# Pacing of the embedding-row gathers on the GPSIMD queue

A Trainium2 kernel in raw Bass, reviewed for correctness before it was run.

## The reference

~~~python
import numpy as np
import jax
import jax.numpy as jnp
def _softmax(x, axis=-1):
    return jax.nn.softmax(x, axis=axis)
def _gelu(x):
    return jax.nn.gelu(x, approximate=True)
def _silu(x):
    return jax.nn.silu(x)
def _sigmoid(x):
    return jax.nn.sigmoid(x)
def _layernorm(x, axis=-1, eps=1e-05):
    m = jnp.mean(x, axis=axis, keepdims=True)
    v = jnp.var(x, axis=axis, keepdims=True)
    return (x - m) / jnp.sqrt(v + eps)
def _scatter_add(tgt, idx, src, axis=0):
    return tgt.at[idx].add(src)
def _segment_sum(src, seg, n):
    return jax.ops.segment_sum(src, seg, n)
kernel_name = 'mk_dlrm_tower_d1_rec_r8_b34b01'
def setup_inputs(seed: int=0):
    np.random.seed(seed)
    _w = jnp.asarray
    def _rec_inputs():
        import jax
        import jax.numpy as jnp
        _tk = jax.random.key(seed)
        ids = jnp.stack([jax.random.randint(jax.random.fold_in(_tk, 200 + f), (2048,), 0, v, jnp.int32) for f, v in enumerate([1000, 1000, 1000, 125000, 12500, 12500, 12500, 1000, 12500, 12500, 1000, 125000, 125000, 12500, 12500, 1000, 1250, 12500, 1000, 1000, 1250, 1000, 1000, 1250, 1000, 1250])], axis=1)
        tbl_0 = 0.05 * jax.random.normal(jax.random.fold_in(_tk, 500 + 0), (1000, 64), jnp.float32)
        tbl_1 = 0.05 * jax.random.normal(jax.random.fold_in(_tk, 500 + 1), (1000, 64), jnp.float32)
        tbl_2 = 0.05 * jax.random.normal(jax.random.fold_in(_tk, 500 + 2), (1000, 64), jnp.float32)
        tbl_3 = 0.05 * jax.random.normal(jax.random.fold_in(_tk, 500 + 3), (125000, 64), jnp.float32)
        tbl_4 = 0.05 * jax.random.normal(jax.random.fold_in(_tk, 500 + 4), (12500, 64), jnp.float32)
        tbl_5 = 0.05 * jax.random.normal(jax.random.fold_in(_tk, 500 + 5), (12500, 64), jnp.float32)
        tbl_6 = 0.05 * jax.random.normal(jax.random.fold_in(_tk, 500 + 6), (12500, 64), jnp.float32)
        tbl_7 = 0.05 * jax.random.normal(jax.random.fold_in(_tk, 500 + 7), (1000, 64), jnp.float32)
        tbl_8 = 0.05 * jax.random.normal(jax.random.fold_in(_tk, 500 + 8), (12500, 64), jnp.float32)
        tbl_9 = 0.05 * jax.random.normal(jax.random.fold_in(_tk, 500 + 9), (12500, 64), jnp.float32)
        tbl_10 = 0.05 * jax.random.normal(jax.random.fold_in(_tk, 500 + 10), (1000, 64), jnp.float32)
        tbl_11 = 0.05 * jax.random.normal(jax.random.fold_in(_tk, 500 + 11), (125000, 64), jnp.float32)
        tbl_12 = 0.05 * jax.random.normal(jax.random.fold_in(_tk, 500 + 12), (125000, 64), jnp.float32)
        tbl_13 = 0.05 * jax.random.normal(jax.random.fold_in(_tk, 500 + 13), (12500, 64), jnp.float32)
        tbl_14 = 0.05 * jax.random.normal(jax.random.fold_in(_tk, 500 + 14), (12500, 64), jnp.float32)
        tbl_15 = 0.05 * jax.random.normal(jax.random.fold_in(_tk, 500 + 15), (1000, 64), jnp.float32)
        tbl_16 = 0.05 * jax.random.normal(jax.random.fold_in(_tk, 500 + 16), (1250, 64), jnp.float32)
        tbl_17 = 0.05 * jax.random.normal(jax.random.fold_in(_tk, 500 + 17), (12500, 64), jnp.float32)
        tbl_18 = 0.05 * jax.random.normal(jax.random.fold_in(_tk, 500 + 18), (1000, 64), jnp.float32)
        tbl_19 = 0.05 * jax.random.normal(jax.random.fold_in(_tk, 500 + 19), (1000, 64), jnp.float32)
        tbl_20 = 0.05 * jax.random.normal(jax.random.fold_in(_tk, 500 + 20), (1250, 64), jnp.float32)
        tbl_21 = 0.05 * jax.random.normal(jax.random.fold_in(_tk, 500 + 21), (1000, 64), jnp.float32)
        tbl_22 = 0.05 * jax.random.normal(jax.random.fold_in(_tk, 500 + 22), (1000, 64), jnp.float32)
        tbl_23 = 0.05 * jax.random.normal(jax.random.fold_in(_tk, 500 + 23), (1250, 64), jnp.float32)
        tbl_24 = 0.05 * jax.random.normal(jax.random.fold_in(_tk, 500 + 24), (1000, 64), jnp.float32)
        tbl_25 = 0.05 * jax.random.normal(jax.random.fold_in(_tk, 500 + 25), (1250, 64), jnp.float32)
        _rk = jax.random.fold_in(_tk, 7)
        r_dense_t = 7.22013e-05 + 1.00017 * jax.random.normal(jax.random.fold_in(_rk, 101), (2048, 256), jnp.float32)
        W_top1 = 0.0360844 * jax.random.normal(jax.random.fold_in(_tk, 801), (768, 512), jnp.float32)
        W_top2 = 0.0441942 * jax.random.normal(jax.random.fold_in(_tk, 802), (512, 256), jnp.float32)
        W_top3 = 0.0625 * jax.random.normal(jax.random.fold_in(_tk, 803), (256, 1), jnp.float32)
        b_top1 = jnp.zeros((512,), jnp.float32)
        b_top2 = jnp.zeros((256,), jnp.float32)
        return (r_dense_t, ids, tbl_0, tbl_1, tbl_2, tbl_3, tbl_4, tbl_5, tbl_6, tbl_7, tbl_8, tbl_9, tbl_10, tbl_11, tbl_12, tbl_13, tbl_14, tbl_15, tbl_16, tbl_17, tbl_18, tbl_19, tbl_20, tbl_21, tbl_22, tbl_23, tbl_24, tbl_25, W_top1, b_top1, W_top2, b_top2, W_top3)
    r_dense_t, ids, tbl_0, tbl_1, tbl_2, tbl_3, tbl_4, tbl_5, tbl_6, tbl_7, tbl_8, tbl_9, tbl_10, tbl_11, tbl_12, tbl_13, tbl_14, tbl_15, tbl_16, tbl_17, tbl_18, tbl_19, tbl_20, tbl_21, tbl_22, tbl_23, tbl_24, tbl_25, W_top1, b_top1, W_top2, b_top2, W_top3 = _rec_inputs()
    def _L0_rec_setup():
        import jax, jax.numpy as jnp
        import numpy as np
        EPS = 1e-05
        NI = 33
        TRIL_I, TRIL_J = np.tril_indices(NI, k=-1)
        def layer_norm(x, g, b):
            m = jnp.mean(x, axis=-1, keepdims=True)
            v = jnp.mean(jnp.square(x - m), axis=-1, keepdims=True)
            return (x - m) * jax.lax.rsqrt(v + EPS) * g + b
        key = jax.random.key(seed)
        ks = jax.random.split(key, 8)
        B, D_DENSE, N_SP, D_SP = (4096, 256, 26, 64)
        E, PROJ, MAXD, NFLAT = (128, 32, 512, 528)
        dense_t = jax.random.normal(ks[0], (B, D_DENSE), dtype=jnp.float32)
        sparse_t = jax.random.normal(ks[1], (B, N_SP, D_SP), dtype=jnp.float32)
        Wd = jax.random.normal(ks[2], (E, D_DENSE), dtype=jnp.float32) / np.sqrt(D_DENSE)
        Ws = jax.random.normal(ks[3], (E, D_SP), dtype=jnp.float32) / np.sqrt(D_SP)
        Wsi = jax.random.normal(ks[4], (PROJ, N_SP), dtype=jnp.float32) / np.sqrt(N_SP)
        Wl = jax.random.normal(ks[5], (MAXD, NFLAT), dtype=jnp.float32) / np.sqrt(NFLAT)
        gd = jnp.ones((E,), jnp.float32)
        bd = jnp.zeros((E,), jnp.float32)
        gs = jnp.ones((E,), jnp.float32)
        bs = jnp.zeros((E,), jnp.float32)
        gsi = jnp.ones((PROJ,), jnp.float32)
        bsi = jnp.zeros((PROJ,), jnp.float32)
        gl = jnp.ones((MAXD,), jnp.float32)
        bl = jnp.zeros((MAXD,), jnp.float32)
        return {'dense_t': dense_t, 'sparse_t': sparse_t, 'Wd': Wd, 'gd': gd, 'bd': bd, 'Ws': Ws, 'gs': gs, 'bs': bs, 'Wsi': Wsi, 'gsi': gsi, 'bsi': bsi, 'Wl': Wl, 'gl': gl, 'bl': bl, 'dims_in_use': 384}
    _L0_rec_all = _L0_rec_setup()
    _L0_rec_in = {k: v for k, v in _L0_rec_all.items() if k in ('Wd', 'gd', 'bd', 'Ws', 'gs', 'bs', 'Wsi', 'gsi', 'bsi', 'Wl', 'gl', 'bl')}
    del _L0_rec_all
    return {'r_dense_t': r_dense_t, 'ids': ids, 'tbl_0': tbl_0, 'tbl_1': tbl_1, 'tbl_2': tbl_2, 'tbl_3': tbl_3, 'tbl_4': tbl_4, 'tbl_5': tbl_5, 'tbl_6': tbl_6, 'tbl_7': tbl_7, 'tbl_8': tbl_8, 'tbl_9': tbl_9, 'tbl_10': tbl_10, 'tbl_11': tbl_11, 'tbl_12': tbl_12, 'tbl_13': tbl_13, 'tbl_14': tbl_14, 'tbl_15': tbl_15, 'tbl_16': tbl_16, 'tbl_17': tbl_17, 'tbl_18': tbl_18, 'tbl_19': tbl_19, 'tbl_20': tbl_20, 'tbl_21': tbl_21, 'tbl_22': tbl_22, 'tbl_23': tbl_23, 'tbl_24': tbl_24, 'tbl_25': tbl_25, 'W_top1': W_top1, 'b_top1': b_top1, 'W_top2': W_top2, 'b_top2': b_top2, 'W_top3': W_top3, 'L0_rec_Wd': _L0_rec_in['Wd'], 'L0_rec_gd': _L0_rec_in['gd'], 'L0_rec_bd': _L0_rec_in['bd'], 'L0_rec_Ws': _L0_rec_in['Ws'], 'L0_rec_gs': _L0_rec_in['gs'], 'L0_rec_bs': _L0_rec_in['bs'], 'L0_rec_Wsi': _L0_rec_in['Wsi'], 'L0_rec_gsi': _L0_rec_in['gsi'], 'L0_rec_bsi': _L0_rec_in['bsi'], 'L0_rec_Wl': _L0_rec_in['Wl'], 'L0_rec_gl': _L0_rec_in['gl'], 'L0_rec_bl': _L0_rec_in['bl']}
def reference(r_dense_t, ids, tbl_0, tbl_1, tbl_2, tbl_3, tbl_4, tbl_5, tbl_6, tbl_7, tbl_8, tbl_9, tbl_10, tbl_11, tbl_12, tbl_13, tbl_14, tbl_15, tbl_16, tbl_17, tbl_18, tbl_19, tbl_20, tbl_21, tbl_22, tbl_23, tbl_24, tbl_25, W_top1, b_top1, W_top2, b_top2, W_top3, L0_rec_Wd, L0_rec_gd, L0_rec_bd, L0_rec_Ws, L0_rec_gs, L0_rec_bs, L0_rec_Wsi, L0_rec_gsi, L0_rec_bsi, L0_rec_Wl, L0_rec_gl, L0_rec_bl):
    import jax
    import jax.numpy as jnp
    def _L0_rec_ref(dense_t, sparse_t, Wd, gd, bd, Ws, gs, bs, Wsi, gsi, bsi, Wl, gl, bl, dims_in_use):
        import jax, jax.numpy as jnp
        import numpy as np
        EPS = 1e-05
        NI = 33
        TRIL_I, TRIL_J = np.tril_indices(NI, k=-1)
        def layer_norm(x, g, b):
            m = jnp.mean(x, axis=-1, keepdims=True)
            v = jnp.mean(jnp.square(x - m), axis=-1, keepdims=True)
            return (x - m) * jax.lax.rsqrt(v + EPS) * g + b
        x = layer_norm(dense_t @ Wd.T, gd, bd)
        y = layer_norm(jnp.einsum('bnd,ed->bne', sparse_t, Ws), gs, bs)
        y = jnp.einsum('bne,pn->bep', y, Wsi)
        y = layer_norm(y, gsi, bsi)
        y = jnp.swapaxes(y, 1, 2)
        T = jnp.concatenate([x[:, None, :], y], axis=1)
        Z = jnp.einsum('bnd,bmd->bnm', T, T)
        Zflat = Z[:, TRIL_I, TRIL_J]
        out = layer_norm(Zflat @ Wl.T, gl, bl)
        maxd = out.shape[-1]
        mask = (jnp.arange(maxd) < dims_in_use).astype(out.dtype)
        return out * mask
    e = jnp.stack([tbl_0[ids[:, 0]], tbl_1[ids[:, 1]], tbl_2[ids[:, 2]], tbl_3[ids[:, 3]], tbl_4[ids[:, 4]], tbl_5[ids[:, 5]], tbl_6[ids[:, 6]], tbl_7[ids[:, 7]], tbl_8[ids[:, 8]], tbl_9[ids[:, 9]], tbl_10[ids[:, 10]], tbl_11[ids[:, 11]], tbl_12[ids[:, 12]], tbl_13[ids[:, 13]], tbl_14[ids[:, 14]], tbl_15[ids[:, 15]], tbl_16[ids[:, 16]], tbl_17[ids[:, 17]], tbl_18[ids[:, 18]], tbl_19[ids[:, 19]], tbl_20[ids[:, 20]], tbl_21[ids[:, 21]], tbl_22[ids[:, 22]], tbl_23[ids[:, 23]], tbl_24[ids[:, 24]], tbl_25[ids[:, 25]]], axis=1)
    z = _L0_rec_ref(r_dense_t, e, L0_rec_Wd, L0_rec_gd, L0_rec_bd, L0_rec_Ws, L0_rec_gs, L0_rec_bs, L0_rec_Wsi, L0_rec_gsi, L0_rec_bsi, L0_rec_Wl, L0_rec_gl, L0_rec_bl, 384)
    z = z.reshape(z.shape[0], -1)
    h = jnp.concatenate([z, r_dense_t], axis=1)
    h = jnp.maximum(h @ W_top1 + b_top1, 0.0)
    h = jnp.maximum(h @ W_top2 + b_top2, 0.0)
    y = h @ W_top3
    return y
_drawn_inputs = setup_inputs
def setup_inputs(seed=0):
    import zlib
    import numpy as np
    out = dict(_drawn_inputs(seed))
    spreads = {'b_top1': (0.0, 0.1),
     'b_top2': (0.0, 0.1),
     'L0_rec_gd': (1.0, 0.6),
     'L0_rec_bd': (0.0, 0.8),
     'L0_rec_gs': (1.0, 0.6),
     'L0_rec_bs': (0.0, 0.1),
     'L0_rec_gsi': (1.0, 0.2),
     'L0_rec_bsi': (0.0, 0.1),
     'L0_rec_gl': (1.0, 0.2),
     'L0_rec_bl': (0.0, 0.1)}
    factors = {}
    for name, (base, spread) in spreads.items():
        noise = np.random.default_rng([zlib.crc32(name.encode()), seed]).standard_normal(out[name].shape)
        drawn = base * np.exp(spread * noise) if base else spread * noise
        out[name] = jnp.asarray(drawn.astype(out[name].dtype))
    for name, factor in factors.items():
        out[name] = (out[name] * factor).astype(out[name].dtype)
    return out
~~~

## The kernel before

This version passed the check below.

Parts that the change does not touch are left out, as marked.

~~~python
from contextlib import ExitStack
import numpy as np
import concourse.bass as bass
from concourse import mybir
F32 = mybir.dt.float32
F32R = mybir.dt.float32r
I32 = mybir.dt.int32
ALU = mybir.AluOpType
ACT = mybir.ActivationFunctionType
AX = mybir.AxisListType.X
EPS = 1e-5
VOCAB = [1000, 1000, 1000, 125000, 12500, 12500, 12500, 1000, 12500, 12500, 1000, 125000, 125000,
         12500, 12500, 1000, 1250, 12500, 1000, 1000, 1250, 1000, 1000, 1250, 1000, 1250]
B = 2048
NF = len(VOCAB)
D = 64
E = 128
NP = 32
DD = 256
ML = 512
USED = 384
H1, H2 = 512, 256
SQ = 4
ROWS = SQ * NF
GU = 8
SU = SQ * GU
UB = 4
SB = UB * SU
GB = UB * GU
NB = B // SB
NG = B // SQ
SLOTS = NP + 2
KC = 5
NK = 18
ZROW = NP * SLOTS
PACK = 384
ZPAD = 3 + NP * (SLOTS + 1)
COL_SUM, COL_ONE, COL_ONES = 31, 63, 64
# ... lines 39 to 57 left out
def dlrm_kernel(nc, a):
    scratch = nc.dram_tensor("products", (NB, 128, GB, SLOTS), F32, kind="Internal").ap()
    with ExitStack() as ctx:
        def sb(name, shape, dt=F32):
            return ctx.enter_context(nc.sbuf_tensor(name, shape, dt))
        def pb(name):
            return ctx.enter_context(nc.psum_tensor(name, [128, 512], F32))
        def sem(name):
            return ctx.enter_context(nc.semaphore(name))
# ... lines 67 to 100 left out
        ids_f = sb("ids_f", [128, 4, ROWS])
        index = sb("index", [ROWS, NG + UB * GU], I32)
        index_now = sb("index_now", [ROWS, UB, GU], I32)
        rows = sb("rows", [ROWS, UB, GU, D])
        et = sb("et", [128, GU // 2, ROWS])
        prod = sb("prod", [ROWS, GU, D])
        var_e = sb("var_e", [ROWS, GU])
        var_g = sb("var_g", [ROWS, GU])
        sd_e = sb("sd_e", [ROWS, GU])
        rs_e = sb("rs_e", [ROWS, GU])
        rows_n = sb("rows_n", [ROWS, GU, D])
        ut = sb("ut", [D + 1, GU, SQ * NP])
        y_sq = sb("y_sq", [E, SU, NP])
        y_sum = sb("y_sum", [E, SU])
        y_sd = sb("y_sd", [E, SU])
        y_rs = sb("y_rs", [E, SU])
        feat = sb("feat", [E, UB, SU, SLOTS])
        zs = sb("zs", [128, 2, GU, SLOTS])
        dense_x = sb("dense_x", [128, DD])
        dt = sb("dt", [128, 2, 128])
        dt_all = sb("dt_all", [128, NB, 2, 128])
        x_stat = sb("x_stat", [128, 6])
        x_mv = sb("x_mv", [128, 2])
        x_sd = sb("x_sd", [128, 1])
        x_rs = sb("x_rs", [128, 1])
        x_hat = sb("x_hat", [128, E])
        x_g = sb("x_g", [128, E])
        x_full = sb("x_full", [128, E])
        zb = sb("zb", [128, ZPAD])
        zt_high = sb("zt_high", [128, KC, 128], F32R)
        zt_low = sb("zt_low", [128, KC, 128], F32R)
        l_stat = sb("l_stat", [128, 6])
        l_mv = sb("l_mv", [128, 2])
        l_sd = sb("l_sd", [128, 1])
        l_rs = sb("l_rs", [128, 1])
        z_hat = sb("z_hat", [128, USED])
        hz = sb("hz", [128, 3, 128])
        h1 = sb("h1", [128, 4, 128])
        h2 = sb("h2", [128, 2, 128])
        y_row = sb("y_row", [1, NB, GB, SQ])
        eps_col = sb("eps_col", [128, 1])
        p_t, p_q, p_u, p_z, p_a, p_b = (pb(n) for n in ("p_t", "p_q", "p_u", "p_z", "p_a", "p_b"))
        p_y = ctx.enter_context(nc.psum_tensor("p_y", [128, 1024], F32))
        skew = zb[:, 3:3 + NP * (SLOTS + 1)].rearrange("b (p k) -> b p k", k=SLOTS + 1)
        plain = zb[:, 0:ZROW].rearrange("b (p c) -> b p c", c=SLOTS)
        ids_in = sem("ids_in")
        eye_in = sem("eye_in")
        base_in = sem("base_in")
        first_in = sem("first_in")
        fold_in = sem("fold_in")
        w1z_in = sem("w1z_in")
        wl_in = sem("wl_in")
        x_weights_in = sem("x_weights_in")
        top_weights_in = sem("top_weights_in")
        ids_float = sem("ids_float")
        ids_turned = sem("ids_turned")
        wc_done = sem("wc_done")
        wc_ready = sem("wc_ready")
        wy_done = sem("wy_done")
        wsi_ready = sem("wsi_ready")
        u_const_done = sem("u_const_done")
        prepared = sem("prepared")
        units_ready = sem("units_ready")
        table_loaded = sem("table_loaded")
        bl_done = sem("bl_done")
        bl_ready = sem("bl_ready")
        fold_ready = sem("fold_ready")
        fold_done = sem("fold_done")
        wk_ready = sem("wk_ready")
        wk_summed = sem("wk_summed")
        wk_high_ready = sem("wk_high_ready")
        top_ready = sem("top_ready")
        gathered = [sem(f"gathered{j}") for j in range(UB)]
        index_ready = sem("index_ready")
        gather_begun = sem("gather_begun")
        et_put = sem("et_put")
        et_ready = sem("et_ready")
        q_done = sem("q_done")
        q_used = sem("q_used")
        var_summed = sem("var_summed")
        var_ready = sem("var_ready")
        sd_ready = sem("sd_ready")
        rs_ready = sem("rs_ready")
        rows_ready = sem("rows_ready")
        u_done = sem("u_done")
        ut_ready = sem("ut_ready")
        y_done = sem("y_done")
        sq_ready = sem("sq_ready")
        y_summed = sem("y_summed")
        y_sd_ready = sem("y_sd_ready")
        y_rs_ready = sem("y_rs_ready")
        y_ready = sem("y_ready")
        z_done = sem("z_done")
        zs_ready = sem("zs_ready")
        z_stored = [sem(f"z_stored{m}") for m in range(2)]
        dense_x_in = sem("dense_x_in")
        dt_put = sem("dt_put")
        dt_ready = sem("dt_ready")
        x_done = sem("x_done")
        x_chain = sem("x_chain")
        x_var_ready = sem("x_var_ready")
        x_sd_ready = sem("x_sd_ready")
        x_ready = sem("x_ready")
        xt_done = sem("xt_done")
        xt_ready = sem("xt_ready")
        zb_in = sem("zb_in")
        read_begun = sem("read_begun")
        sum_put = sem("sum_put")
        zt_done = sem("zt_done")
        zt_ready = sem("zt_ready")
        zt_low_ready = sem("zt_low_ready")
        pack_done = sem("pack_done")
        pack_ready = sem("pack_ready")
        l_done = sem("l_done")
        l_stat_ready = sem("l_stat_ready")
        l_var_ready = sem("l_var_ready")
        l_sd_ready = sem("l_sd_ready")
        l_rs_ready = sem("l_rs_ready")
        z_hat_ready = sem("z_hat_ready")
        hz_done = sem("hz_done")
        hz_ready = sem("hz_ready")
        h1_done = sem("h1_done")
        h1_ready = sem("h1_ready")
        h2_done = sem("h2_done")
        h2_ready = sem("h2_ready")
        out_done = sem("out_done")
        out_ready = sem("out_ready")
        out_stored = sem("out_stored")
        def after(eng, semaphore, count):
            if not isinstance(count, int) or count > 0:
                eng.wait_ge(semaphore, count)
        def stages(n):
            return n < NB, 1 <= n <= NB, 2 <= n
        def iterations(eng, body, peel=False):
            body(0, 0)
            body(1, 1)
            with eng.Fori(2, NB - 1 if peel else NB) as i:
                body(i, 2)
            if peel:
                body(NB - 1, NB - 1)
            body(NB, NB)
            body(NB + 1, NB + 1)
        def present(n, j):
            units, layer, _ = stages(n)
            return units, (layer if j < 1 else units), (layer if j < 2 else units)
        CUT = (2, 1)
        FOLD = ((0, 1), (2,), (3, 4))
        assert [c for chunks in FOLD for c in chunks] == list(range(KC))
        N_FIRST, N_X, N_TOP = 5, 3, 5
        block = ctx.enter_context(nc.Block())
        @block.sync
        def _(sp):
            sp.dma_start(ids[:], a["ids"].rearrange("(t g s) f -> g t (s f)", g=128, s=SQ)).then_inc(ids_in, 16)
            sp.dma_start(eye[:], a["eye"]).then_inc(eye_in, 16)
            sp.dma_start(row_base[:], a["row_base"]).then_inc(base_in, 16)
            sp.dma_start(ws[:], a["Ws"]).then_inc(first_in, 16)
            sp.dma_start(centre[:], a["centre"]).then_inc(first_in, 16)
            sp.dma_start(gs_bs[:], a["gs_bs"]).then_inc(first_in, 16)
            sp.dma_start(wsi[:], a["Wsi_blocks"]).then_inc(first_in, 16)
            sp.dma_start(last_one[:], a["last_one"]).then_inc(first_in, 16)
            sp.dma_start(pair_gb[:], a["pair_gb"]).then_inc(fold_in, 16)
            sp.dma_start(masks[:], a["masks"]).then_inc(fold_in, 16)
            sp.dma_start(w1z[:], a["W1"][0:USED, :].rearrange("(c p) m -> p c m", p=128)).then_inc(w1z_in, 16)
            sp.dma_start(gl_bl[:], a["gl_bl"]).then_inc(w1z_in, 16)
            sp.dma_start(wl[:], a["Wl_rows"].rearrange("(c p) m -> p c m", p=128)).then_inc(wl_in, 16)
            dense = a["dense"].rearrange("(n g s) d -> n s g d", g=GB, s=SQ)
            def load_dense(i):
                for s in range(SQ):
                    sp.dma_start(dense_x[32 * s:32 * s + 32, :], dense[i, s]).then_inc(dense_x_in, 16)
            def body(i, n):
                units, layer, top = stages(n)
                for j in range(UB):
                    if j == 2 and n < NB - 1:
                        sp.wait_ge(dt_put, i + 1)
                        load_dense(i + 1)
                    if present(n, j)[2]:
                        of, quarter = (i - 1 if j < 2 else i), (j - 2) % UB
                        sp.wait_ge(zs_ready, UB * i + j - 1)
                        sp.dma_start(scratch[of, :, GU * quarter:GU * quarter + GU, :],
                                     zs[:, j % 2]).then_inc(z_stored[j % 2], 16)
                    if j == 1 and layer:
                        for m in range(2):
                            sp.wait_ge(z_stored[m], 32 * i)
                        sp.sem_inc(read_begun, 1)
                        for s in range(SQ):
                            sp.dma_start(plain[32 * s:32 * s + 32],
                                         scratch[i - 1, 32 * s:32 * s + 32, :, :].rearrange("p g c -> g p c")
                                         ).then_inc(zb_in, 16)
            load_dense(0)
            sp.dma_start(wd[:], a["WdT"].rearrange("(c p) e -> p c e", p=128)).then_inc(x_weights_in, 16)
            sp.dma_start(gd_b[:], a["gd_rows"]).then_inc(x_weights_in, 16)
            sp.dma_start(bd_b[:], a["bd_rows"]).then_inc(x_weights_in, 16)
            sp.wait_ge(et_put, 1)
            sp.dma_start(b1[:], a["b1"]).then_inc(top_weights_in, 16)
            sp.dma_start(w1[:, 3:5, :], a["W1"][ML:ML + DD, :].rearrange("(c p) m -> p c m", p=128)
                         ).then_inc(top_weights_in, 16)
            sp.dma_start(w2[:], a["W2"].rearrange("(c p) m -> p c m", p=128)).then_inc(top_weights_in, 16)
            sp.dma_start(b2[:], a["b2"]).then_inc(top_weights_in, 16)
            sp.dma_start(w3[:], a["W3"]).then_inc(top_weights_in, 16)
            iterations(sp, body, peel=True)
            sp.wait_ge(out_ready, NB)
            sp.dma_start(a["out"].rearrange("(a b) c -> a (b c)", a=1),
                         y_row[:].rearrange("p n g s -> p (n g s)")).then_inc(out_stored, 16)
            sp.wait_ge(out_stored, 16)
        @block.gpsimd
        def _(pool):
            def body(i):
                for j in range(UB):
                    pool.wait_ge(index_ready, UB * i + j + 1)
                    pool.sem_inc(gather_begun, 1)
                    for g in range(GU):
                        pool.indirect_dma_start(
                            out=rows[:, j, g, :], out_offset=None, in_=a["table"],
                            in_offset=bass.IndirectOffsetOnAxis(ap=index_now[:, j, g:g + 1], axis=0),
                        ).then_inc(gathered[j], 16)
            body(0)
            with pool.Fori(1, NB) as i:
                body(i)
        @block.tensor
        def _(pe):
            pe.wait_ge(eye_in, 16)
            pe.wait_ge(ids_float, 1)
            nc.tensor.transpose(p_z[0:ROWS, 0:128], ids_f[:, 0, :], eye[:]).then_inc(ids_turned, 1)
            pe.wait_ge(ids_float, 2)
            for t in range(1, 4):
                last = nc.tensor.transpose(p_a[0:ROWS, 128 * t:128 * t + 128], ids_f[:, t, :], eye[:])
            last.then_inc(ids_turned, 1)
            pe.wait_ge(first_in, 16 * N_FIRST)
            nc.tensor.matmul(p_b[:, 0:D], centre[:], ws[:], start=True, stop=True).then_inc(wc_done, 1)
            pe.wait_ge(wc_ready, 2)
            nc.tensor.transpose(p_t[0:D + 1, 0:E], wc_gs[:], eye[:])
            nc.tensor.matmul(p_q[0:D, 0:D], wc[:], wc[:], start=True, stop=True)
            nc.tensor.matmul(p_q[D:2 * D, 0:D], wc[:], wc[:], start=True, stop=True).then_inc(wy_done, 1)
            pe.wait_ge(wsi_ready, 1)
            nc.tensor.matmul(p_u[0:D + 1, 0:SQ * NP], last_one[:], wsi_c[:].rearrange("r s p -> r (s p)"),
                             start=True, stop=True).then_inc(u_const_done, 1)
            pe.wait_ge(units_ready, 1)
            def body(i, n):
                units, layer, top = stages(n)
                for j in range(UB):
                    k = UB * i + j
                    now, lag1, lag2 = present(n, j)
                    if now:
                        pe.wait_ge(gathered[j], 16 * GU * (i + 1))
                        after(pe, et_ready, k)
                        for m in range(GU // 2):
                            last = nc.tensor.transpose(
                                p_t[:, ROWS * m:ROWS * m + ROWS],
                                rows[:, j, 2 * m:2 * m + 2, :].rearrange("r g d -> r (g d)"), eye[0:ROWS, 0:ROWS])
                        last.then_inc(et_put, 1)
                    if j == 0 and units:
                        after(pe, zt_low_ready, 2 * (i - 1))
                        pe.wait_ge(dense_x_in, 64 * (i + 1))
                        for c in range(2):
                            last = nc.tensor.transpose(p_a[:, 128 * c:128 * c + 128],
                                                       dense_x[:, 128 * c:128 * c + 128], eye[:])
                        last.then_inc(dt_put, 1)
                    if lag1:
                        pe.wait_ge(rows_ready, k)
                        after(pe, ut_ready, 2 * (k - 1))
                        for g in range(GU // 2):
                            for h in range(2):
                                last = nc.tensor.matmul(p_u[D * h:D * h + D, 128 * g:128 * g + 128],
                                                        rows_n[:, GU // 2 * h + g, :],
                                                        wsi_c[:].rearrange("r s p -> r (s p)"), start=True, stop=True)
                        last.then_inc(u_done, 1)
                    if now:
                        pe.wait_ge(et_ready, k + 1)
                        after(pe, q_used, k)
                        for m in range(GU // 2):
                            last = nc.tensor.matmul(p_q[0:ROWS, 128 * m:128 * m + 128], et[:, m, :], gram[:],
                                                    start=True, stop=True)
                        last.then_inc(q_done, 1)
                    if j == 0 and top:
                        pe.wait_ge(z_hat_ready, i - 1)
                        for c in range(3):
                            last = nc.tensor.transpose(p_b[:, 128 * c:128 * c + 128],
                                                       z_hat[:, 128 * c:128 * c + 128], eye[:])
                        last.then_inc(hz_done, 1)
                    if j == 2 and units:
                        pe.wait_ge(x_ready, i + 1)
                        nc.tensor.transpose(p_a[:, 128:256], x_full[:], eye[:]).then_inc(xt_done, 1)
                    if j == 3 and top:
                        pe.wait_ge(h2_ready, 2 * (i - 1))
                        for c in range(2):
                            last = nc.tensor.matmul(p_b[0:1, 256:384], w3[:, c:c + 1], h2[:, c, :],
                                                    start=c == 0, stop=c == 1)
                        last.then_inc(out_done, 1)
                    if j == 3 and layer:
                        if n == 1:
                            pe.wait_ge(wk_summed, 1)
                        pe.wait_ge(zb_in, 64 * i)
                        if units:
                            pe.wait_ge(xt_ready, i + 1)
                        for k4 in range(16):
                            q = k4 % 4
                            last = nc.tensor.matmul(p_a[32 * q:32 * q + 32, 32 * (k4 - q):32 * (k4 - q) + 128],
                                                    skew[:, :, k4], eye[:], start=True, stop=True)
                        last.then_inc(zt_done, 1)
                        pe.wait_ge(sum_put, i)
                        after(pe, out_ready, i - 1)
                        for q, products in enumerate((skew[:, :, 16], skew[:, :, 17], plain[:, :, 1], plain[:, :, 0])):
                            last = nc.tensor.matmul(p_b[32 * q:32 * q + 32, PACK:PACK + 128], products, eye[:],
                                                    start=True, stop=True)
                        last.then_inc(pack_done, 1)
                    if lag1:
                        after(pe, y_ready, k - 1)
                        for h in range(2):
                            pe.wait_ge(ut_ready, 2 * k - 1 + h)
                            last = nc.tensor.matmul(p_y[:, 512 * h:512 * h + 512], wy[:],
                                                    ut[:, 4 * h:4 * h + 4, :].rearrange("d g c -> d (g c)"),
                                                    start=True, stop=True)
                        last.then_inc(y_done, 1)
                    if j == 0 and units:
                        pe.wait_ge(dt_ready, 2 * (i + 1))
                        pe.wait_ge(x_weights_in, 16 * N_X)
                        for c in range(2):
                            last = nc.tensor.matmul(p_a[:, 0:E], dt[:, c, :], wd[:, c, :], start=c == 0, stop=c == 1)
                        last.then_inc(x_done, 1)
                    if lag2:
                        pe.wait_ge(y_ready, k - 1)
                        pe.wait_ge(xt_ready, i if j < 2 else i + 1)
                        if n == 0 and j == 2:
                            pe.wait_ge(bl_ready, 1)
                        after(pe, zs_ready, k - 2)
                        for g in range(GU):
                            for s in range(SQ):
                                f = feat[:, (j - 2) % UB, SQ * g + s, :]
                                last = nc.tensor.matmul(p_z[32 * s:32 * s + 32, SLOTS * g:SLOTS * g + SLOTS],
                                                        f[:, 2:SLOTS], f, start=True, stop=True)
                        last.then_inc(z_done, 1)
                    if n == 0 and j >= 1:
                        if j == 1:
                            pe.wait_ge(wl_in, 16)
                            pe.wait_ge(fold_ready, 1)
                        for c in FOLD[j - 1]:
                            last = nc.tensor.matmul(p_b[:], fold[:, c, :], wl[:, c, :], start=c == 0, stop=c == KC - 1)
                        if j == 3:
                            last.then_inc(fold_done, 1)
                    if n == 0 and j == 0:
                        pe.wait_ge(w1z_in, 32)
                        for m in range(4):
                            for c in range(3):
                                last = nc.tensor.matmul(p_z[:, m:m + 1], w1z[:, c, 128 * m:128 * m + 128],
                                                        gl_bl[:, 1, c:c + 1], start=c == 0, stop=c == 2)
                        last.then_inc(bl_done, 1)
                    if j == 0 and top:
                        pe.wait_ge(dt_ready, 2 * (i - 1))
                        pe.wait_ge(hz_ready, i - 1)
                        for m in range(CUT[n == NB]):
                            for c in range(5):
                                nc.tensor.matmul(p_b[:, 128 * m:128 * m + 128], w1[:, c, 128 * m:128 * m + 128],
                                                 hz[:, c, :] if c < 3 else dt_all[:, i - 2, c - 3, :],
                                                 start=c == 0, stop=c == 4)
                    if j == 1 and top:
                        for m in range(CUT[n == NB], 4):
                            for c in range(5):
                                last = nc.tensor.matmul(p_b[:, 128 * m:128 * m + 128],
                                                        w1[:, c, 128 * m:128 * m + 128],
                                                        hz[:, c, :] if c < 3 else dt_all[:, i - 2, c - 3, :],
                                                        start=c == 0, stop=c == 4)
                        last.then_inc(h1_done, 1)
                    if j == 2 and top:
                        pe.wait_ge(h1_ready, 4 * (i - 1))
                        for m in range(2):
                            for c in range(4):
                                last = nc.tensor.matmul(p_b[:, 128 * m:128 * m + 128],
                                                        w2[:, c, 128 * m:128 * m + 128], h1[:, c, :],
                                                        start=c == 0, stop=c == 3)
                        last.then_inc(h2_done, 1)
                    if j == 3 and layer:
                        pe.wait_ge(zt_ready, i)
                        pe.wait_ge(zt_low_ready, 2 * i - 1)
                        if n == 1:
                            pe.wait_ge(top_ready, 1)
                        for c in range(KC):
                            nc.tensor.matmul(p_b[:], zt_high[:, c, :], wk_low[:, c, :], start=c == 0, stop=False)
                        for c in range(KC):
                            nc.tensor.matmul(p_b[:], zt_high[:, c, :], wk_high[:, c, :], start=False, stop=False)
                        pe.wait_ge(zt_low_ready, 2 * i)
                        for c in range(KC):
                            last = nc.tensor.matmul(p_b[:], zt_low[:, c, :], wk_high[:, c, :], start=False,
                                                    stop=c == KC - 1)
                        last.then_inc(l_done, 1)
            iterations(pe, body)
        @block.scalar
        def _(act):
            act.wait_ge(units_ready, 1)
            nc.scalar.activation(x_sd[:], eps_col[:], ACT.Sqrt).then_inc(table_loaded, 1)
            act.wait_ge(table_loaded, 1)
            def body(i, n):
                units, layer, top = stages(n)
                for j in range(UB):
                    k = UB * i + j
                    now, lag1, lag2 = present(n, j)
                    if j == 3 and top:
                        act.wait_ge(h2_done, i - 1)
                        after(act, out_done, i - 2)
                        for m in range(2):
                            nc.scalar.activation(h2[:, m, :], p_b[:, 128 * m:128 * m + 128], ACT.Relu,
                                                 bias=b2[:, m:m + 1]).then_inc(h2_ready, 1)
                    if now:
                        act.wait_ge(et_put, k + 1)
                        after(act, q_done, k)
                        nc.scalar.copy(et[:].rearrange("d m r -> d (m r)"), p_t[:, 0:ROWS * GU // 2]).then_inc(et_ready, 1)
                    if j == 0 and top:
                        act.wait_ge(l_var_ready, i - 1)
                        nc.scalar.activation(l_sd[:], l_mv[:, 1:2], ACT.Sqrt, bias=eps_col[:]).then_inc(l_sd_ready, 1)
                    if lag1:
                        act.wait_ge(u_done, k)
                        after(act, y_done, k - 1)
                        for h in range(2):
                            nc.scalar.copy(ut[0:D, GU // 2 * h:GU // 2 * (h + 1), :].rearrange("d g c -> d (g c)"),
                                           p_u[D * h:D * h + D, :]).then_inc(ut_ready, 1)
                    if j == 0 and units:
# ... lines 516 to 548 left out
                    if lag2:
                        act.wait_ge(z_done, k - 1)
                        after(act, z_stored[j % 2], 16 * (2 * i + (j - 2) // 2))
                        nc.scalar.copy(zs[:, j % 2].rearrange("r g c -> r (g c)"), p_z[:, 0:GU * SLOTS]).then_inc(zs_ready, 1)
                    if lag1:
                        act.wait_ge(y_summed, k)
# ... lines 555 to 568 left out
        def _(dve):
# ... lines 570 to 573 left out
            dve.wait_ge(ids_turned, 1)
            nc.vector.tensor_scalar(index_now[:].rearrange("r j g -> r (j g)"), p_z[0:ROWS, 0:UB * GU], row_base[:], None,
                                    ALU.add).then_inc(index_ready, UB)
            nc.vector.tensor_scalar(index[:, 0:128], p_z[0:ROWS, 0:128], row_base[:], None, ALU.add).then_inc(prepared, 1)
# ... lines 578 to 598 left out
            dve.wait_ge(u_const_done, 1)
            nc.vector.tensor_copy(ut[D:D + 1, :, :], p_u[D:D + 1, 0:SQ * NP].unsqueeze(1).to_broadcast([1, GU, SQ * NP])
                                  ).then_inc(prepared, 1)
            dve.wait_ge(prepared, 13)
# ... lines 603 to 651 left out
            def body(i, n):
                units, layer, top = stages(n)
                for j in range(UB):
# ... lines 655 to 667 left out
                    if now:
# ... lines 669 to 678 left out
                        after(dve, u_done, k)
                        nc.vector.tensor_tensor(rows_n[:], rows[:, j, :, :], rs_e[:].unsqueeze(2).to_broadcast([ROWS, GU, D]),
                                                ALU.mult).then_inc(rows_ready, 1)
                        nc.vector.tensor_copy(index_now[:, j, :], index[:, bass.ds(GU * (k + UB), GU)]).then_inc(index_ready, 1)
                    if j == 3 and layer:
                        dve.wait_ge(pack_done, i)
# ... lines 685 to 727 left out
_TABLES = [f"tbl_{f}" for f in range(NF)]
def kernel(**inputs):
# ... lines 730 to 756 left out
    arrays = {
# ... lines 758 to 778 left out
        "row_base": np.tile(base, SQ).reshape(ROWS, 1),
# ... lines 780 to 782 left out
    a = {k: nc.dram_tensor(f"in_{k}", v.shape, mybir.dt.from_np(v.dtype), kind="ExternalInput").ap()
         for k, v in arrays.items()}
    a["out"] = nc.dram_tensor("out_y", (B, 1), F32, kind="ExternalOutput").ap()
# ... lines 786 to 789 left out
~~~

## The change

Each quarter of a trip gathers eight groups of 104 embedding rows with indirect DMAs that share one completion semaphore per quarter. The change bounds how many of these gathers are outstanding. From the third gather on, the GPSIMD queue waits on `gathered[j]` until all but one of the gathers already issued in the quarter have completed, so at most two run together. The consumer's wait for the full count is unchanged.

~~~diff
--- before.py
+++ after.py
@@ -308,8 +308,10 @@
                 for j in range(UB):
                     pool.wait_ge(index_ready, UB * i + j + 1)
                     pool.sem_inc(gather_begun, 1)
                     for g in range(GU):
+                        if g >= 2:
+                            pool.wait_ge(gathered[j], 16 * (GU * i + g - 1))
                         pool.indirect_dma_start(
                             out=rows[:, j, g, :], out_offset=None, in_=a["table"],
                             in_offset=bass.IndirectOffsetOnAxis(ap=index_now[:, j, g:g + 1], axis=0),
                         ).then_inc(gathered[j], 16)
~~~

## The check

The check is the build for the chip, then a run in the instruction-level simulator with its race detector on. The run must end, and the outputs must be finite and agree with the reference within bounds. The ways it can end:

A. it passes
B. a data race: two accesses to the same memory (SBUF, PSUM or DRAM) that nothing orders, a PSUM bank conflict among them
C. a semaphore race: a wait that different increments can meet, or an increment or clear that is not ordered with a wait and can change what the wait sees
D. deadlock or hang: instructions wait on each other for ever, whether the build finds the cycle, the simulator stops, or the run times out
E. NaN or inf turns up in an output or on the way
F. wrong values: finite, but they differ from the reference by more than the check allows
G. a read of memory that was never written or still holds another tile's data, or an access out of bounds
H. the build refuses the kernel: no space, an operand or instruction that the hardware rules do not allow, or a check of the builder such as low-precision accumulation
I. the chip stops the program with an error

## The review, before the run

Constants: GU = 8, UB = 4, ROWS = 104, SB = 128, NB = 16. The change adds six waits per quarter in the GPSIMD block and touches no operand.

**Count of `gathered[j]`.** Each trip adds 8 × 16 = 128. The tensor engine waits with `pe.wait_ge(gathered[j], 16 * GU * (i + 1))`, which is the full total and is still correct. On trip `i` the new waits ask for 128·i + 16, 32, 48, 64, 80 and 96 at g = 2 to 7. By then the queue has issued 128·i + 32, 48, 64, 80, 96 and 112. Every target is reachable, so the waits cannot block for ever. The largest value is 2048.

**Start of a trip.** Gathers of trip i ≥ 1 follow `pool.wait_ge(index_ready, UB * i + j + 1)`. That increment is made by the vector engine's copy into `index_now[:, j, :]`, after `rows_n` of the previous trip has been formed. The variance feeding that step comes through `q_done` and `et_put`, behind the tensor engine's full wait. The semaphore therefore stands at exactly 128·i when the trip begins, and nothing is left over from the previous trip.

**What meets each new wait.** At i = 0, g = 2, gathers 0 and 1 have both been issued with `.then_inc(gathered[j], 16)`, and nothing was awaited between them. The wait asks for 16 while 32 are pending. Gather 0 can meet it, or gather 1, or a mixture of their increments.

At g = 3 the target is 32 and 48 have been issued. If the first wait was met by gather 1, gather 0 may still be open, so the 32 can come from gathers 1 and 2. The same surplus of 16 exists at all six waits of all four quarters on every trip.

The Trainium skill's page "DMA: Bandwidth & Descriptors" says that a DMA's 16 increments come from engines that finish independently. It adds that two DMAs in flight on one semaphore can satisfy a lower count with the later one's increments. Issue from a single queue does not order their completion.

The rest of the kernel avoids this shape. `first_in`, `fold_in`, `zb_in`, `dense_x_in` and `top_weights_in` are awaited at the total issued. Successive loads on the sync queue that are needed at different times have their own semaphores: `ids_in`, `eye_in`, `base_in`, `wl_in`. `z_stored` is split by parity, and the scalar engine's wait before it refills `zs` leaves one store open per semaphore. The new waits are the visible partial count over several open DMAs.

**Data.** The ambiguous wait guards no bytes. Gathers write distinct `rows[:, j, g, :]`, the indices are stable until the quarter is consumed, and readers wait for 128·(i + 1). No data race or wrong value follows from it. A detector that judges the semaphore itself can still reject the wait.

**Checked and found safe.**
- `rows` reuse: the vector engine's last read precedes the increment of `index_ready` on the same engine, and the tensor engine's transposes precede it through `et_put` and `q_done`.
- `index_now` reuse: the overwrite comes after the full gather of that quarter.
- `gather_begun`: still incremented once per quarter before the first gather, so its counts are unchanged.
- Loop expressions: `16 * (GU * i + g - 1)` is the same affine form as waits already used inside loops, with a constant trip number in the peeled body.
- Waiting on its own DMAs: the queue waits only for gathers already issued, and none of those waits on a later instruction.
- Shapes, PSUM banks, numerics and initialisation: untouched.

**Least trust:** `pool.wait_ge(gathered[j], 16 * (GU * i + g - 1))`. The remaining way to pass is a detector that treats gathers on one GPSIMD queue as completing in order. The kernel's many separate load semaphores argue against that for DMA queues in general.

Chances: A 15%, B 2%, C 79%, D 1%, E 0.5%, F 0.5%, G 0.5%, H 1%, I 0.5%.

Forecast: C

## The result

The version failed with a semaphore race.

~~~text
SemaphoreRace: Pool (I-237) waits for semaphore $127 gathered0 >= 16, which can be met by Pool (I-231) (incremented it to 16) and also by Pool (I-234) (incremented it to 32): on hardware the wait may pass after either.
~~~

## The repair

A later version passed the same check. Against the failing version:

~~~diff
--- before.py
+++ after.py
@@ -164,19 +164,19 @@
         table_loaded = sem("table_loaded")
         bl_done = sem("bl_done")
         bl_ready = sem("bl_ready")
         fold_ready = sem("fold_ready")
         fold_done = sem("fold_done")
         wk_ready = sem("wk_ready")
         wk_summed = sem("wk_summed")
         wk_high_ready = sem("wk_high_ready")
         top_ready = sem("top_ready")
-        gathered = [sem(f"gathered{j}") for j in range(UB)]
+        gathered = [[sem(f"gathered{j}_{odd}") for odd in range(2)] for j in range(UB)]
         index_ready = sem("index_ready")
         gather_begun = sem("gather_begun")
         et_put = sem("et_put")
         et_ready = sem("et_ready")
         q_done = sem("q_done")
         q_used = sem("q_used")
         var_summed = sem("var_summed")
         var_ready = sem("var_ready")
         sd_ready = sem("sd_ready")
@@ -304,23 +304,24 @@
             sp.wait_ge(out_stored, 16)
         @block.gpsimd
         def _(pool):
             def body(i):
                 for j in range(UB):
                     pool.wait_ge(index_ready, UB * i + j + 1)
                     pool.sem_inc(gather_begun, 1)
                     for g in range(GU):
                         if g >= 2:
-                            pool.wait_ge(gathered[j], 16 * (GU * i + g - 1))
+                            pool.wait_ge(gathered[j][g % 2], 16 * (GU // 2 * i + g // 2))
+                            pool.sem_inc(gather_begun, 1)
                         pool.indirect_dma_start(
                             out=rows[:, j, g, :], out_offset=None, in_=a["table"],
                             in_offset=bass.IndirectOffsetOnAxis(ap=index_now[:, j, g:g + 1], axis=0),
-                        ).then_inc(gathered[j], 16)
+                        ).then_inc(gathered[j][g % 2], 16)
             body(0)
             with pool.Fori(1, NB) as i:
                 body(i)
         @block.tensor
         def _(pe):
             pe.wait_ge(eye_in, 16)
             pe.wait_ge(ids_float, 1)
             nc.tensor.transpose(p_z[0:ROWS, 0:128], ids_f[:, 0, :], eye[:]).then_inc(ids_turned, 1)
             pe.wait_ge(ids_float, 2)
@@ -337,19 +338,20 @@
             nc.tensor.matmul(p_u[0:D + 1, 0:SQ * NP], last_one[:], wsi_c[:].rearrange("r s p -> r (s p)"),
                              start=True, stop=True).then_inc(u_const_done, 1)
             pe.wait_ge(units_ready, 1)
             def body(i, n):
                 units, layer, top = stages(n)
                 for j in range(UB):
                     k = UB * i + j
                     now, lag1, lag2 = present(n, j)
                     if now:
-                        pe.wait_ge(gathered[j], 16 * GU * (i + 1))
+                        for odd in range(2):
+                            pe.wait_ge(gathered[j][odd], 16 * GU // 2 * (i + 1))
                         after(pe, et_ready, k)
                         for m in range(GU // 2):
                             last = nc.tensor.transpose(
                                 p_t[:, ROWS * m:ROWS * m + ROWS],
                                 rows[:, j, 2 * m:2 * m + 2, :].rearrange("r g d -> r (g d)"), eye[0:ROWS, 0:ROWS])
                         last.then_inc(et_put, 1)
                     if j == 0 and units:
                         after(pe, zt_low_ready, 2 * (i - 1))
                         pe.wait_ge(dense_x_in, 64 * (i + 1))
~~~

## Why

**The fault.** All eight gathers of a quarter increment one semaphore with `.then_inc(gathered[j], 16)`. The added line `pool.wait_ge(gathered[j], 16 * (GU * i + g - 1))` waits for part of that count while more than that part has already been issued.

**The trip in the message.** The tool names `gathered0`, which is j = 0, and the target 16. The expression `16 * (GU * i + g - 1)` equals 16 only where 8·i + g = 2. With g at least 2, that is i = 0 and g = 2, in the peeled `body(0)`. This is the first of the new waits that the queue reaches.

Before it, the queue has issued two gathers on this semaphore, g = 0 and g = 1. Nothing is awaited between them, because the new wait starts at `if g >= 2:`. Two increments of 16 are therefore pending against a target of 16. The message lists exactly two candidates, I-231 (to 16) and I-234 (to 32), so they are those two gathers.

Nothing orders the completion of the two, so "at least 16" does not say which gather has finished. The same surplus of 16 recurs at the other five waits of each quarter: 48 issued against 32 at g = 3, up to 112 against 96 at g = 7. The tool reported the first. Its verdict on the others was not run.

The bound itself was also weaker than it looks. The wait can leave up to 16 of the quarter's increments outstanding, and those can be spread over several gathers. It does not prove that only one earlier gather is still open.

**What the repair does.** `gathered = [[sem(f"gathered{j}_{odd}") for odd in range(2)] for j in range(UB)]` splits each quarter's semaphore by the parity of g. Each gather now ends in `.then_inc(gathered[j][g % 2], 16)`.

The wait becomes `pool.wait_ge(gathered[j][g % 2], 16 * (GU // 2 * i + g // 2))`. On trip i, before gather g, the number of gathers issued on that parity is 4·i + g // 2, which is the target divided by 16. The wait thus asks for everything issued on that semaphore. From g = 2 on, gather g is issued only after gather g − 2 has completed, and a later trip's first two wait on `index_ready`, which follows the tensor engine's full wait, so each semaphore has at most one gather open. Within a quarter at most two gathers run together, one per parity. Across quarters the bound is looser: the first two gathers of a quarter do not wait for the last two of the quarter before.

The tensor engine's wait had to follow. `pe.wait_ge(gathered[j][odd], 16 * GU // 2 * (i + 1))` over both parities asks for 64·(i + 1) on each, which is again the full count.

These lines cure the ambiguity. They keep the pacing within a quarter and make every wait on `gathered` name definite gathers.

**Not settled.** The repair also adds `pool.sem_inc(gather_begun, 1)` after each new wait. The message does not mention `gather_begun`, and no wait on it appears in the printed code. The count argument above does not need this line. Whether the repair passes without it was not run.

## On a chip

On a chip the new wait could pass before the gather it was meant for had finished: the Trainium skill's page "DMA: Bandwidth & Descriptors" says that two DMAs in flight on one semaphore can fill a lower count between them. In the printed code the harm ends at looser pacing, since the gathers write distinct rows and the tensor engine's `pe.wait_ge(gathered[j], 16 * GU * (i + 1))` still asks for the full count. That rests on the code and the skill page; no chip run is shown.

## The review in hindsight

The review was right, and the deciding step was to set increments issued beside the target: "The wait asks for 16 while 32 are pending." That is the exact wait and pair of gathers in the message. It also separated the semaphore from the data by noting that the wait "guards no bytes", which argued against B and F. Its remark that `z_stored` is split by parity with one store open per semaphore describes the shape the repair later took.

One real flaw is that some items are stated more firmly than the printed code allows. It says that `fold_in` and `top_weights_in` are awaited at the total issued, and that the vector engine's step runs behind `q_done`. The lines that would show those waits are left out. None of this bears on the verdict.

## What to carry to other kernels

When a wait is added to limit how many DMAs are outstanding, compare its target with the total already issued on that semaphore at that point. If the issued total is larger and more than one of those DMAs may still be in flight, different increments can meet the wait, even when all the DMAs come from one queue. Use one semaphore per in-flight slot, for instance by parity for two slots, so that each wait asks for the full count issued on it. Then change every consumer's wait to the new per-semaphore totals.
